# A change to a kernel

A Trainium2 kernel in raw Bass. Each change is traced through the code before it is run; then its result is given, and at the end why.

## The inputs

From the reference program:

~~~python
kernel_name = 'mk_recurrent_d1_jaxref_r8_d7aa6b'
~~~

The reference program's inputs, by name, type and shape:

~~~text
L0_attn_x: float32 [16, 512, 128]
L0_attn_conv_w: float32 [128, 1, 4]
L0_attn_conv_b: float32 [128]
L0_attn_W_r: float32 [128, 128]
L0_attn_b_r: float32 [128]
L0_attn_W_i: float32 [128, 128]
L0_attn_b_i: float32 [128]
L0_attn_log_a: float32 [128]
L0_attn_W_out: float32 [128, 128]
L0_attn_gamma: float32 [128]
L0_ffn_wqkv: float32 [2, 128, 1536]
L0_ffn_q_scale: float32 [2, 64]
L0_ffn_k_scale: float32 [2, 64]
L0_ffn_wo: float32 [2, 512, 128]
L0_ffn_ln_g: float32 [2, 128]
L0_ffn_ln_b: float32 [2, 128]
L0_ffn_w1: float32 [2, 128, 682]
L0_ffn_b1: float32 [2, 682]
L0_ffn_w2: float32 [2, 341, 128]
L0_ffn_b2: float32 [2, 128]
~~~

## The kernel

This version passes the check below.

~~~python
from contextlib import ExitStack
import numpy as np
import concourse.bass as bass
from concourse import mybir
F32 = mybir.dt.float32
BF16 = mybir.dt.bfloat16
ALU = mybir.AluOpType
ACT = mybir.ActivationFunctionType
AX = mybir.AxisListType.X
NB, L, D = 16, 512, 128
TPB = L // 128
NT = NB * TPB
DEPTH, HEADS, DH, WIN = 2, 8, 64, 64
INNER = HEADS * DH
HID = 341
CH = [(0, 128), (128, 128), (256, 85)]
LN_EPS = 1e-5
RMS_EPS = 1e-6
LN2 = 0.6931471805599453
class Queue:
    def __init__(self, sem):
        self.sem, self.items, self.count, self.seen, self.last = sem, [], 0, {}, None
    def wait(self, *toks):
        for t in toks:
            if t is not None and self.seen.get(id(t[0]), 0) < t[1]:
                self.seen[id(t[0])] = t[1]
                self.items.append(lambda e, t=t: e.wait_ge(t[0], t[1]))
    def put(self, ins):
        self.items.append(ins)
    def run(self, ins, *waits):
        self.wait(*waits)
        self.count += 1
        self.last = (self.sem, self.count)
        self.items.append(lambda e: ins(e).then_inc(self.sem, 1))
        return self.last
    def emit(self, e):
        for i in self.items:
            i(e)
class Dma:
    def __init__(self, sem):
        self.sem, self.count = sem, 0
    def start(self, q, out, in_, *waits):
        q.wait(*waits)
        self.count += 16
        q.put(lambda e: e.dma_start(out, in_).then_inc(self.sem, 16))
        return (self.sem, self.count)
def mm(out, lhsT, rhs, start=True, stop=True):
    return lambda e: e.matmul(out, lhsT, rhs, start=start, stop=stop, skip_group_check=True)
def tr(out, in_, ident):
    return lambda e: e.transpose(out, in_, ident)
def act(out, in_, f, **kw):
    return lambda e: e.activation(out, in_, f, **kw)
def tt(out, a, b, op):
    return lambda e: e.tensor_tensor(out, a, b, op)
def ts(out, a, s1, s2, op0, op1=None):
    if op1 is None:
        return lambda e: e.tensor_scalar(out, a, s1, None, op0)
    return lambda e: e.tensor_scalar(out, a, s1, s2, op0, op1)
def stt(out, a, s, b, op0, op1):
    return lambda e: e.scalar_tensor_tensor(out, a, s, b, op0, op1)
def cp(out, a):
    return lambda e: e.tensor_copy(out, a)
def zero(out, v=0.0):
    return lambda e: e.memset(out, v)
def program(nc, d, out):
    ctx = ExitStack()
    with ctx:
        def sb(name, shape, dt=F32):
            return ctx.enter_context(nc.sbuf_tensor(name, shape, dt))
        def sem(name):
            return ctx.enter_context(nc.semaphore(name))
        pe, sc, ve, po, sp = (Queue(sem(n)) for n in ("s_pe", "s_act", "s_dve", "s_pool", "s_sp"))
        X = sb("X", [128, NB * L])
        A = sb("A", [128, NB * L])
        B = sb("B", [128, NB * L])
        wqkv = sb("wqkv", [128, DEPTH, 3 * INNER])
        wo = sb("wo", [128, DEPTH, 4, 128])
        w1 = sb("w1", [128, DEPTH, 2 * HID])
        w2 = sb("w2", [128, DEPTH, 3, 128])
        wr = sb("wr", [128, 3, 128])
        tabl = sb("tabl", [128, 2, TPB, 2, DH])
        qks = sb("qks", [128, 2, DEPTH, 2, DH])
        cols = sb("cols", [128, 32])
        gam = sb("gam", [128, 128])
        idf = sb("idf", [128, 128])
        idb = sb("idb", [128, 128], BF16)
        avg = sb("avg", [128, 128])
        mask = sb("mask", [128, 2, 512], BF16)
        cst = sb("cst", [128, 8])
        ab = sb("ab", [128, 16])
        st = sb("st", [128, 4, 6])
        mv = sb("mv", [128, NT, 2])
        rst = sb("rst", [128, NT])
        ss = sb("ss", [128, 16])
        rr = sb("rr", [128, 16])
        nm = sb("nm", [128, 8])
        den = sb("den", [128, 8])
        rden = sb("rden", [128, 8])
        t1 = sb("t1", [128, 1024])
        t3 = sb("t3", [128, 1024])
        t2 = sb("t2", [128, 1024])
        P = sb("P", [128, 8, 128])
        PT = sb("PT", [128, 8, 128])
        qbd = sb("qbd", [128, 8, 128])
        kT = sb("kT", [128, 4, 64 + L])
        Vn = sb("Vn", [128, TPB, INNER])
        Vs = sb("Vs", [128, TPB, INNER])
        oT = sb("oT", [128, 4, L])
        hT = sb("hT", [128, 2, L])
        h2 = sb("h2", [128, L])
        sq = sb("sq", [128, L])
        rsd = sb("rsd", [128, L])
        ps = ctx.enter_context(nc.psum_tensor("ps", [128, 8, 512], F32))
        CB, BR, BI, LA, CW = (cols[:, i:i + 1] for i in range(5))
        cw = [cols[:, 4 + j:5 + j] for j in range(4)]
        def lcol(l, j):
            return cols[:, 8 + 9 * l + j:9 + 9 * l + j]
        one, eps_ln, eps_rms, ln2x8 = (cst[:, i:i + 1] for i in range(4))
        ld = Dma(sem("s_ld"))
        lw = Dma(sem("s_lw"))
        lt = Dma(sem("s_tab"))
        ring = [Dma(sem(f"s_x{i}")) for i in range(4)]
        xt = [t1[:, 0:512], t1[:, 512:1024], t2[:, 0:512], t2[:, 512:1024]]
        xd = d["x"].rearrange("b (t p) d -> b p t d", p=128)
        od = out.rearrange("b (t p) d -> b p t d", p=128)
        def load_x(b, *waits):
            return ring[b % 4].start(sp, xt[b % 4].rearrange("p (t d) -> p t d", t=TPB), xd[b], *waits)
        xtok = {}
        for b in range(4):
            xtok[b] = load_x(b)
        for t_, n in ((cols, "cols"), (idf, "idf"), (wr, "wr")):
            small = ld.start(sp, t_[:], d[n])
        for t_, n in ((wqkv, "wqkv"), (idb, "idb"), (mask, "mask"), (avg, "avg"), (wo, "wo"),
                      (w1, "w1"), (w2, "w2")):
            big = lw.start(sp, t_[:], d[n])
        big = lw.start(sp, gam[:], d["gamma"].partition_broadcast(128))
        for i, n in enumerate(("q_scale", "k_scale")):
            flat = d[n].rearrange("l e -> (l e)")
            big = lw.start(sp, qks[:, i, :, 0, :], d[n].partition_broadcast(128))
            big = lw.start(sp, qks[:, i, :, 1, 0:32], d[n][:, 32:64].partition_broadcast(128))
            big = lw.start(sp, qks[:, i, :, 1, 32:64], d[n][:, 0:32].partition_broadcast(128))
        for i, v in enumerate((1.0, LN_EPS, RMS_EPS, 8 * LN2)):
            ve.run(zero(cst[:, i:i + 1], v))
        ve.run(zero(qbd[:]))
        ve.run(zero(kT[:, :, 0:64]))
        ve.run(zero(Vs[0:64, 0, :]))
        ve.run(zero(hT[64:128, :, 0:1]))
        consts = ve.run(zero(h2[64:128, 0:1]))
        def barrier():
            toks = [q.last for q in (pe, sc, ve, po) if q.last]
            for q in (pe, sc, ve, po, sp):
                q.wait(*toks)
        sc.put(lambda e: e.preload_act_table_set("natural_log_exp_and_others"))
        sc.wait(consts)
        xn = [A[:, 0:512], A[:, 512:1024]]
        xn_free = {}
        for b in range(NB):
            xb = xt[b % 4].rearrange("p (t d) -> p t d", t=TPB)
            ve.wait(xtok[b])
            for t in range(TPB):
                k = ve.run(lambda e, t=t, xb=xb: e.bn_stats(st[:, t, :], xb[:, t, :]))
            ve.wait(k)
            for t in range(TPB):
                k = ve.run(lambda e, t=t, b=b: e.bn_aggr(mv[:, b * TPB + t, :], st[:, t, :]))
            r4 = rst[:, b * TPB:(b + 1) * TPB]
            k = sc.run(act(r4, mv[:, b * TPB:(b + 1) * TPB, 1], ACT.Ln, bias=eps_ln), k)
            k = sc.run(act(r4, r4, ACT.Exp, scale=-0.5), k)
            ve.wait(k, xn_free.get(b - 2))
            for t in range(TPB):
                n = b * TPB + t
                k = ve.run(ts(xn[b % 2][:, t * 128:(t + 1) * 128], xb[:, t, :], mv[:, n, 0:1], rst[:, n:n + 1],
                              ALU.subtract, ALU.mult))
            if b + 4 < NB:
                xtok[b + 4] = load_x(b + 4, k)
            pe.wait(k, small, xn_free.get(("ps", b - 2)))
            for t in range(TPB):
                k = pe.run(tr(ps[:, b % 2, t * 128:(t + 1) * 128], xn[b % 2][:, t * 128:(t + 1) * 128], idf[:]))
            xn_free[b] = k
            xn_free["ps", b] = sc.run(act(X[:, b * L:(b + 1) * L], ps[:, b % 2, :], ACT.Copy), k)
        barrier()
        ax, ez, u, dd, lnu, ru, la8 = (ab[:, i:i + 1] for i in range(7))
        nx, mx = ab[:, 7:8], ab[:, 8:9]
        k = ve.run(ts(nx, LA, -1.0, None, ALU.mult), small)
        k = ve.run(tt(ax, LA, nx, ALU.max), k)
        k = sc.run(act(ez, ax, ACT.Exp, scale=-1.0), k)
        k = ve.run(ts(u, ez, 1.0, None, ALU.add), k)
        k2 = sc.run(act(lnu, u, ACT.Ln), k)
        k = ve.run(ts(dd, u, -1.0, None, ALU.add), k)
        k = ve.run(tt(dd, ez, dd, ALU.subtract), k)
        ve.run(ts(mx, nx, 0.0, None, ALU.max))
        k = ve.run(lambda e: e.reciprocal(ru, u), k)
        k = ve.run(stt(dd, dd, ru, lnu, ALU.mult, ALU.add), k, k2)
        k = ve.run(tt(dd, dd, mx, ALU.add), k)
        la = ve.run(ts(la8, dd, -8.0, None, ALU.mult), k)
        xc = [t1[:, 0:512], t1[:, 512:1024]]
        it = [t2[:, 0:512], t2[:, 512:1024]]
        free = {}
        for b in range(NB):
            x = X[:, b * L:(b + 1) * L]
            y = xc[b % 2]
            k = ve.run(ts(y, x, cw[3], CB, ALU.mult, ALU.add), free.get(("pe", b - 2)))
            for s in (1, 2, 3):
                k = ve.run(stt(y[:, s:], x[:, :L - s], cw[3 - s], y[:, s:], ALU.mult, ALU.add), k)
            p0, p1 = 2 * (b % 2), 2 * (b % 2) + 1
            k1 = pe.run(mm(ps[:, p0, :], wr[:, 0, :], y), k, free.get(("r", b - 2)))
            k2 = pe.run(mm(ps[:, p1, :], wr[:, 1, :], y), free.get(("i", b - 2)))
            free["pe", b] = k2
            free["r", b] = sc.run(act(A[:, b * L:(b + 1) * L], ps[:, p0, :], ACT.Sigmoid, bias=BR), k1)
            k = sc.run(act(it[b % 2], ps[:, p1, :], ACT.Sigmoid, bias=BI), k2, free.get(("dv", b - 2)))
            free["i", b] = k
            free["dv", b] = ve.run(tt(B[:, b * L:(b + 1) * L], it[b % 2], y, ALU.mult), k)
        barrier()
        sc.put(lambda e: e.preload_act_table_set("natural_log_exp_and_others"))
        ea = {}
        for b in range(NB):
            a = A[:, b * L:(b + 1) * L]
            ea[b] = sc.run(act(a, a, ACT.Exp, scale=la8), la)
        w4 = [t1[:, 0:512], t1[:, 512:1024], t2[:, 0:512], t2[:, 512:1024]]
        sr, hs = {}, {}
        for b in range(NB):
            a, w = A[:, b * L:(b + 1) * L], w4[b % 4]
            k = po.run(tt(w, a, a, ALU.mult), ea[b], hs.get(("w", b - 4)))
            k = ve.run(ts(w, w, 1.0, -1.0, ALU.min, ALU.mult), k)
            k = sc.run(act(w, w, ACT.Sqrt, bias=one), k)
            bb = B[:, b * L:(b + 1) * L]
            k = ve.run(tt(bb, bb, w, ALU.mult), k)
            hs["w", b] = k
            hs[b] = ve.run(lambda e, a=a, bb=bb: e.tensor_tensor_scan(a, a, bb, 0.0, ALU.mult, ALU.add), k)
        barrier()
        sc.put(lambda e: e.preload_act_table_set("natural_log_exp_and_others"))
        free = {}
        for b in range(NB):
            a, w, bk = A[:, b * L:(b + 1) * L], w4[b % 4], b % 4
            pe.wait(hs[b], free.get(b - 4))
            for t in range(TPB):
                k = pe.run(mm(ps[:, bk, t * 128:(t + 1) * 128], a[:, t * 128:(t + 1) * 128], wr[:, 2, :]))
            k = sc.run(act(w, ps[:, bk, :], ACT.Square), k, free.get(("w", b - 4)))
            r4 = rst[:, b * TPB:(b + 1) * TPB]
            k = ve.run(lambda e, w=w, r4=r4: e.tensor_reduce(r4, w.rearrange("p (t d) -> p t d", t=TPB), AX, ALU.add), k)
            free["w", b] = k
            k = sc.run(act(r4, r4, ACT.Ln, scale=1.0 / D, bias=eps_rms), k)
            k = sc.run(act(r4, r4, ACT.Exp, scale=-0.5), k)
            ve.wait(k, big)
            for t in range(TPB):
                k = ve.run(stt(a[:, t * 128:(t + 1) * 128], ps[:, bk, t * 128:(t + 1) * 128],
                               rst[:, b * TPB + t:b * TPB + t + 1], gam[:], ALU.mult, ALU.mult))
            free[b] = k
        barrier()
        vs_lo = [Dma(sem(f"s_vl{t}")) for t in range(TPB)]
        vs_hi = [Dma(sem(f"s_vh{t}")) for t in range(TPB)]
        for l in range(DEPTH):
            sc.put(lambda e: e.preload_act_table_set("natural_log_exp_and_others"))
            tb = lt.start(sp, tabl[:], d["tab"])
            for i in range(2):
                for s in range(2):
                    k = ve.run(tt(tabl[:, i, :, s, :], tabl[:, i, :, s, :],
                                  qks[:, i, l, s, :].unsqueeze(1).to_broadcast([128, TPB, DH]), ALU.mult), big, tb)
            tabk = k
            T = {}
            tq = [t1, t3]
            def shift_in(b):
                x = X[:, b * L:(b + 1) * L]
                h = hT[:, b % 2, :]
                free = T.get(("vm", 4 * b - 5))
                ve.run(cp(h[0:64, :], x[0:64, :]), free, T.get(("x", b)))
                T["h", b] = ve.run(cp(h[64:128, 1:L], x[64:128, 0:L - 1]))
            def turn_qk(i):
                c0 = tq[i % 2][:]
                pe.wait(T["tn", i], T.get(("PT", i - 1)))
                for bank in (5, 6):
                    for c in range(4):
                        m = 4 * (bank - 5) + c
                        k = pe.run(tr(ps[:, bank, c * 128:(c + 1) * 128], c0[:, m * 128:(m + 1) * 128], idf[:]))
                    T["tp", i, bank] = k
                T["tqk", i] = k
            def keep_qk(i):
                t = i % TPB
                src = ps[:, 5, :].rearrange("p (g q) -> p g q", q=64)
                sc.run(act(qbd[0:64, :, 0:64], src[0:64], ACT.Copy), T["tp", i, 5], T.get(("sim", i - 1)))
                sc.run(act(qbd[64:128, :, 64:128], src[64:128], ACT.Copy))
                T["qk", i] = sc.run(act(kT[:, :, 64 + t * 128:64 + (t + 1) * 128],
                                        ps[:, 6, :].rearrange("p (c q) -> p c q", c=4), ACT.Copy), T["tp", i, 6])
            def qk_proj(i):
                b, t = divmod(i, TPB)
                h = hT[:, b % 2, t * 128:(t + 1) * 128]
                pe.wait(T["h", b], T.get(("t2", i - 1)), big)
                for n in range(2):
                    k = pe.run(mm(ps[:, n, :], h, wqkv[:, l, n * 512:(n + 1) * 512]))
                T["qkv", i] = k
            def square(i):
                s2 = t2[:].rearrange("p (h e) -> p h e", e=DH)
                s16 = ps[:, 0:2, :].rearrange("p i (h e) -> p (i h) e", e=DH)
                k = sc.run(act(s2, s16, ACT.Square), T["qkv", i], T.get(("add", i - 1)))
                k = ve.run(lambda e: e.tensor_reduce(ss[:], s2, AX, ALU.add), k, T.get(("rr", i - 1)))
                T["ss", i] = ve.run(ts(ss[:], ss[:], 1e-24, None, ALU.max), k)
            def rotate(i):
                t = i % TPB
                r1 = tq[i % 2]
                qk = ps[:, 0:2, :].rearrange("p i (h e) -> p i h e", e=DH)
                o1 = r1[:].rearrange("p (i h e) -> p i h e", i=2, e=DH)
                o2 = t2[:].rearrange("p (i h e) -> p i h e", i=2, e=DH)
                C = tabl[:, :, t, 0, :].unsqueeze(2).to_broadcast([128, 2, HEADS, DH])
                S = tabl[:, :, t, 1, :]
                ve.run(tt(o1, qk, C, ALU.mult), tabk, T.get(("tqk", i - 2)))
                for s in range(2):
                    k = ve.run(tt(o2[:, :, :, 32 * s:32 * s + 32], qk[:, :, :, 32 - 32 * s:64 - 32 * s],
                                  S[:, :, 32 * s:32 * s + 32].unsqueeze(2).to_broadcast([128, 2, HEADS, 32]), ALU.mult))
                T["t2", i] = k
                T["add", i] = po.run(tt(r1[:], r1[:], t2[:], ALU.add), k)
            def v_proj(i):
                b, t = divmod(i, TPB)
                h = hT[:, b % 2, t * 128:(t + 1) * 128]
                pe.wait(T["h", b], T.get(("v", i - 1)))
                T["vm", i] = pe.run(mm(ps[:, 2, :], h, wqkv[:, l, 1024:1536]))
            def keep_v(i):
                t = i % TPB
                T["v", i] = sc.run(act(Vn[:, t, :], ps[:, 2, :], ACT.Copy), T["vm", i], T.get(("av", i - 4)),
                                   T.get(("vs", i - 4)), T.get(("vslo", i - 3)))
                shift_v(i)
            def shift_v(i):
                t = i % TPB
                if t > 0:
                    T["vslo", i] = vs_lo[t].start(sp, Vs[0:64, t, :], Vn[64:128, t - 1, :], T["v", i], T.get(("av", i - 4)))
                T["vs", i] = vs_hi[t].start(sp, Vs[64:128, t, :], Vn[0:64, t, :], T["v", i], T.get(("av", i - 4)))
            def norm_rt(i):
                k = sc.run(act(rr[:], ss[:], ACT.Ln, scale=65536.0), T["ss", i], T.get(("tn", i - 1)))
                T["rr", i] = sc.run(act(rr[:], rr[:], ACT.Exp, scale=-0.5, bias=ln2x8), k)
            def scale_qk(i):
                v = tq[i % 2][:].rearrange("p (h e) -> p h e", e=DH)
                T["tn", i] = po.run(tt(v, v, rr[:].unsqueeze(2).to_broadcast([128, 16, DH]), ALU.mult),
                                    T["add", i], T["rr", i])
            def turn_p(i):
                pe.wait(T["pn", i], T.get(("qk", i + 1)))
                for g in range(8):
                    k = pe.run(tr(ps[:, 5 + g // 4, (g % 4) * 128:(g % 4 + 1) * 128], P[:, g, :], idf[:]))
                T["tp2", i] = k
            def keep_p(i):
                T["PT", i] = sc.run(act(PT[:], ps[:, 5:7, :].rearrange("p s (g q) -> p (s g) q", g=4), ACT.Copy),
                                    T["tp2", i], T.get(("av", i - 1)))
            def sims(i):
                t = i % TPB
                pe.wait(T["qk", i], T.get(("e", i - 1)))
                for s in range(2):
                    pe.put(mm(ps[:, 3 + s, :], idb[:], mask[:, min(t, 1), :], True, False))
                    for c in (2 * s, 2 * s + 1):
                        for w in range(2):
                            g = 2 * c + w
                            k0 = t * 128 + w * 64
                            k = pe.run(mm(ps[:, 3 + s, (g % 4) * 128:(g % 4 + 1) * 128], qbd[:, g, :],
                                          kT[:, c, k0:k0 + 128], False, True))
                T["sim", i] = k
            def row_max(i):
                S8 = ps[:, 3:5, :].rearrange("p s (g k) -> p (s g) k", g=4)
                T["nm", i] = ve.run(lambda e: e.tensor_reduce(nm[:], S8, AX, ALU.max, negate=True),
                                    T["sim", i], T.get(("e", i - 1)))
            def exps(i):
                sc.wait(T["nm", i], T.get(("tp2", i - 1)), T.get(("pn", i - 1)))
                for g in range(8):
                    k = sc.run(act(P[:, g, :], ps[:, 3 + g // 4, (g % 4) * 128:(g % 4 + 1) * 128], ACT.Exp,
                                   bias=nm[:, g:g + 1], accum_out=den[:, g:g + 1]))
                T["e", i] = k
            def normalise(i):
                k = ve.run(lambda e: e.reciprocal(rden[:], den[:]), T["e", i])
                T["pn", i] = ve.run(tt(P[:], P[:], rden[:].unsqueeze(2).to_broadcast([128, 8, 128]), ALU.mult), k)
            def attend(i):
                b, t = divmod(i, TPB)
                pe.wait(T["PT", i], T["v", i], T["vs", i], T.get(("vslo", i)), T.get(("o", i - 1)), T.get("misc"))
                for c in range(4):
                    for w in range(2):
                        for hh in range(2):
                            V = Vn if w else Vs
                            h = 2 * c + hh
                            k = pe.run(mm(ps[64 * hh:64 * hh + 64, 7, c * 128 + w * 64:c * 128 + w * 64 + 64],
                                          V[:, t, h * DH:(h + 1) * DH], PT[:, 2 * c + w, 64 * hh:64 * hh + 64]))
                T["av", i] = k
            def keep_o(i):
                b, t = divmod(i, TPB)
                T["o", i] = sc.run(act(oT[:, :, t * 128:(t + 1) * 128],
                                       ps[:, 7, :].rearrange("p (c q) -> p c q", c=4), ACT.Copy),
                                   T["av", i], T.get(("wo", b - 1)))
            def proj(b):
                pe.wait(T["o", 4 * b + 3])
                for c in range(4):
                    k = pe.run(mm(ps[:, 7, :], wo[:, l, c, :], oT[:, c, :], c == 0, c == 3))
                T["wo", b] = k
                x = X[:, b * L:(b + 1) * L]
                k = ve.run(tt(x, ps[:, 7, :], x, ALU.add), k)
                T["misc"] = k
                ve.run(cp(h2[0:64, :], x[0:64, :]), k, T.get(("hn", b - 1)))
                T["h2", b] = ve.run(cp(h2[64:128, 1:L], x[64:128, 0:L - 1]))
            def mean(b):
                k = pe.run(mm(ps[:, 7, :], avg[:], h2[:]), T["h2", b], T["o", min(4 * b + 4, NT - 1)])
                T["misc"] = T["hc", b] = ve.run(tt(sq[:], h2[:], ps[:, 7, :], ALU.subtract), k, T.get(("hn", b - 1)))
                T["sq", b] = sc.run(act(rsd[:], sq[:], ACT.Square), T["hc", b], T.get(("hn", b - 1)))
            def var(b):
                l9 = lcol(l, 0), lcol(l, 1)
                k = pe.run(mm(ps[:, 7, :], avg[:], rsd[:]), T["sq", b], T["o", min(4 * b + 5, NT - 1)])
                k = sc.run(act(rsd[:], ps[:, 7, :], ACT.Ln, bias=eps_ln), k)
                T["misc"] = k
                k = sc.run(act(rsd[:], rsd[:], ACT.Exp, scale=-0.5), k)
                hn = B[:, b * L:(b + 1) * L]
                k = ve.run(tt(hn, sq[:], rsd[:], ALU.mult), k)
                T["hn", b] = ve.run(ts(hn, hn, l9[0], l9[1], ALU.mult, ALU.add), k)
            shift_in(0)
            for i in range(NT + 9):
                j, n = i - 2, i - 3
                if 0 <= j < NT:
                    turn_qk(j)
                    keep_qk(j)
                if i >= 7 and (i - 7) % 4 == 0 and (i - 7) // 4 < NB:
                    proj((i - 7) // 4)
                if i >= 8 and (i - 8) % 4 == 0 and (i - 8) // 4 < NB:
                    mean((i - 8) // 4)
                if i >= 9 and (i - 9) % 4 == 0 and (i - 9) // 4 < NB:
                    var((i - 9) // 4)
                if i < NT:
                    qk_proj(i)
                    square(i)
                    norm_rt(i)
                if 0 <= j < NT:
                    sims(j)
                    row_max(j)
                if i < NT:
                    rotate(i)
                    scale_qk(i)
                if 0 <= n < NT:
                    turn_p(n)
                    keep_p(n)
                if 0 <= j < NT:
                    exps(j)
                    normalise(j)
                if i < NT:
                    v_proj(i)
                    keep_v(i)
                    if i % TPB == 2 and i // TPB + 1 < NB:
                        shift_in(i // TPB + 1)
                if 0 <= n < NT:
                    attend(n)
                    keep_o(n)
            barrier()
            gl = [t1[:, 0:512], t1[:, 512:1024], t2[:, 0:512]]
            hh = [P[:].rearrange("p g q -> p (g q)"), PT[:].rearrange("p g q -> p (g q)")]
            hx = [[hh[0][:, 0:512], hh[0][:, 512:1024], t2[:, 512:1024]],
                  [hh[1][:, 0:512], hh[1][:, 512:1024], rsd[:]]]
            U = {}
            for b in range(NB + 1):
                if b < NB:
                    hn = B[:, b * L:(b + 1) * L]
                    for j, (o, n) in enumerate(CH):
                        kg = pe.run(mm(ps[0:n, 3 + j, :], w1[:, l, HID + o:HID + o + n], hn), U.get(("g", j)))
                        ka = pe.run(mm(ps[0:n, j, :], w1[:, l, o:o + n], hn), U.get(("a", j)))
                        U["g", j] = sc.run(act(gl[j][0:n, :], ps[0:n, 3 + j, :], ACT.Gelu,
                                               bias=lcol(l, 6 + j)[0:n, :]), kg, U.get(("a", j)))
                        U["a", j] = ve.run(stt(hx[b % 2][j][0:n, :], ps[0:n, j, :], lcol(l, 3 + j)[0:n, :],
                                               gl[j][0:n, :], ALU.add, ALU.mult), ka, U["g", j], U.get(("y", b - 2)))
                        U["h", b] = U["a", j]
                if b >= 1:
                    c = b - 1
                    pe.wait(U["h", c], U.get(("x", c - 2)))
                    for j, (o, n) in enumerate(CH):
                        k = pe.run(mm(ps[:, 6 + c % 2, :], w2[0:n, l, j, :], hx[c % 2][j][0:n, :], j == 0, j == 2))
                    U["y", c] = k
                    x = X[:, c * L:(c + 1) * L]
                    U["x", c] = ve.run(stt(x, ps[:, 6 + c % 2, :], lcol(l, 2), x, ALU.add, ALU.add), k)
            barrier()
        st_out = [Dma(sem(f"s_o{i}")) for i in range(4)]
        last, fr, ot = {}, {}, {}
        for b in range(4):
            xtok[b] = load_x(b)
        gs = [P[:].rearrange("p g q -> p (g q)")[:, 0:512], P[:].rearrange("p g q -> p (g q)")[:, 512:1024],
              PT[:].rearrange("p g q -> p (g q)")[:, 0:512], PT[:].rearrange("p g q -> p (g q)")[:, 512:1024]]
        for b in range(NB):
            x, s, g, bk = X[:, b * L:(b + 1) * L], A[:, b * L:(b + 1) * L], gs[b % 4], b % 4
            pe.wait(fr.get(b - 4))
            for t in range(TPB):
                k = pe.run(tr(ps[:, bk, t * 128:(t + 1) * 128], x[:, t * 128:(t + 1) * 128], idf[:]))
            fr[b] = k = sc.run(act(g, ps[:, bk, :], ACT.Silu), k, ot.get(b - 4))
            k = ve.run(tt(g, g, s, ALU.mult), k)
            k = ve.run(tt(g, g, xt[b % 4], ALU.add), k, xtok[b])
            ot[b] = st_out[bk].start(sp, od[b], g.rearrange("p (t d) -> p t d", t=TPB), k)
            last[bk] = ot[b]
            if b + 4 < NB:
                xtok[b + 4] = load_x(b + 4, k)
        sp.wait(*last.values())
        block = ctx.enter_context(nc.Block())
        @block.tensor
        def _(e):
            pe.emit(e)
        @block.scalar
        def _(e):
            sc.emit(e)
        @block.vector
        def _(e):
            ve.emit(e)
        @block.gpsimd
        def _(e):
            po.emit(e)
        @block.sync
        def _(e):
            sp.emit(e)
def constants():
    f = np.float32
    half = np.arange(0, DH, 2, dtype=f)
    inv = (f(1.0) / np.power(f(10000.0), half / f(DH), dtype=f)).astype(f)
    t = np.arange(L, dtype=f)
    fr = (t[:, None] * inv[None, :]).astype(f)
    fr = np.concatenate([fr, fr], -1).astype(np.float64)
    base = (half + f(0.4 * DH)) / f(1.4 * DH)
    power = (t - f(L // 2)) / f(WIN // 2)
    scale = np.power(base[None, :].astype(np.float64), power[:, None].astype(np.float64))
    scale = np.concatenate([scale, scale], -1)
    cos, sin = np.cos(fr), np.sin(fr)
    sgn = np.concatenate([-np.ones(32), np.ones(32)])[None, :]
    tab = np.stack([np.stack([8 * cos * scale, 8 * sin * scale * sgn], 1),
                    np.stack([cos / scale, sin / scale * sgn], 1)], 0)
    tab = tab.reshape(2, TPB, 128, 2, DH).transpose(2, 0, 1, 3, 4).astype(f)
    q = np.arange(64)[:, None]
    k = np.arange(128)[None, :]
    ok = (k >= q) & (k <= q + 64)
    first = ok & (k >= 64)
    mask = np.zeros((2, 2, 64, 2, 2, 128), f)
    for v in range(2):
        for w in range(2):
            good = first if (v == 0 and w == 0) else ok
            mask[v, :, :, :, w, :] = np.where(good, 0.0, -1e30)[None, :, None, :]
    mask = mask.reshape(2, 128, 512).transpose(1, 0, 2)
    eye = np.eye(128, dtype=f)
    return tab, mask, eye
def kernel(**inputs):
    import ml_dtypes
    import concourse.bacc as bacc
    from concourse.bass_utils import run_bass_kernel_spmd as run
    a = {n.split("_", 2)[2]: np.ascontiguousarray(v) for n, v in inputs.items()}
    tab, mask, eye = constants()
    cols = np.zeros((128, 32), np.float32)
    cols[:, 0], cols[:, 1], cols[:, 2], cols[:, 3] = a["conv_b"], a["b_r"], a["b_i"], a["log_a"]
    cols[:, 4:8] = a["conv_w"][:, 0, :]
    w2 = np.zeros((128, DEPTH, 3, 128), np.float32)
    for l in range(DEPTH):
        c = cols[:, 8 + 9 * l:17 + 9 * l]
        c[:, 0], c[:, 1], c[:, 2] = a["ln_g"][l], a["ln_b"][l], a["b2"][l]
        for j, (o, n) in enumerate(CH):
            c[:n, 3 + j] = a["b1"][l, o:o + n]
            c[:n, 6 + j] = a["b1"][l, HID + o:HID + o + n]
            w2[:n, l, j, :] = a["w2"][l, o:o + n, :]
    feed = {
        "x": a["x"], "cols": cols, "idf": eye, "idb": eye.astype(ml_dtypes.bfloat16),
        "mask": mask.astype(ml_dtypes.bfloat16), "avg": np.full((128, 128), 1.0 / D, np.float32), "tab": tab,
        "wr": np.stack([a["W_r"].T, a["W_i"].T, a["W_out"].T], 1),
        "wqkv": a["wqkv"].transpose(1, 0, 2), "w1": a["w1"].transpose(1, 0, 2), "w2": w2,
        "wo": a["wo"].reshape(DEPTH, 4, 128, 128).transpose(2, 0, 1, 3),
        "gamma": a["gamma"], "q_scale": a["q_scale"], "k_scale": a["k_scale"],
    }
    feed = {n: np.ascontiguousarray(v) for n, v in feed.items()}
    nc = bacc.Bacc("TRN2", target_bir_lowering=False, num_devices=1)
    d = {n: nc.dram_tensor(f"in_{n}", v.shape, mybir.dt.from_np(v.dtype), kind="ExternalInput").ap() for n, v in feed.items()}
    out = nc.dram_tensor("out_0", (NB, L, D), F32, kind="ExternalOutput").ap()
    program(nc, d, out)
    r = run(nc, [{f"in_{n}": v for n, v in feed.items()}], core_ids=[0])
    return r.results[0]["out_0"]
~~~

## The check

Each version is built for the chip and then run in the instruction-level simulator with its race detector on. The run must end, and the outputs must be finite and agree with the reference within bounds. A version can fail by a data race, a semaphore race, a deadlock, NaN or inf, wrong values, a read of memory that it has not written, or a refusal by the build. The simulator fills memory that was never written with NaN and refuses most reads of bytes that still belong to an earlier tile. The race detector takes semaphore waits and drains, with what follows from them, as order. Queue order serves between TensorE's matmuls and transposes, except in the row-tile case below; on another engine it does not order a compute instruction's write after an earlier compute instruction's read, whatever the distance. It also counts as data races, when nothing orders them, two engines on one PSUM bank and 32-partition quadrant, reads included; two matmuls from different row tiles of one tiling mode into one bank and quadrant; and two Pool instructions in which different Q7 cores both read or both write the same 16 partitions, the cores being counted from each operand's start partition. A wait on an engine's compute instruction covers its earlier compute instructions. Most reads of SBUF or PSUM bytes last written under another tensor's name are refused, padding included.

## Change 1, to the kernel above

~~~diff
--- before.py
+++ after.py
@@ -258,6 +258,10 @@
             tabk = k
             T = {}
             tq = [t1, t3]
+            def vbank(i):
+                return 2 if i % 2 else 7
+            def obank(i):
+                return vbank(i + 4)
             def shift_in(b):
                 x = X[:, b * L:(b + 1) * L]
                 h = hT[:, b % 2, :]
@@ -277,9 +281,10 @@
                 t = i % TPB
                 src = ps[:, 5, :].rearrange("p (g q) -> p g q", q=64)
                 sc.run(act(qbd[0:64, :, 0:64], src[0:64], ACT.Copy), T["tp", i, 5], T.get(("sim", i - 1)))
-                sc.run(act(qbd[64:128, :, 64:128], src[64:128], ACT.Copy))
-                T["qk", i] = sc.run(act(kT[:, :, 64 + t * 128:64 + (t + 1) * 128],
-                                        ps[:, 6, :].rearrange("p (c q) -> p c q", c=4), ACT.Copy), T["tp", i, 6])
+                T["qk", i] = sc.run(act(qbd[64:128, :, 64:128], src[64:128], ACT.Copy))
+                T["kt", i] = ve.run(cp(kT[:, :, 64 + t * 128:64 + (t + 1) * 128],
+                                       ps[:, 6, :].rearrange("p (c q) -> p c q", c=4)), T["tp", i, 6],
+                                    T.get(("sim", i - 1)))
             def qk_proj(i):
                 b, t = divmod(i, TPB)
                 h = hT[:, b % 2, t * 128:(t + 1) * 128]
@@ -310,11 +315,11 @@
             def v_proj(i):
                 b, t = divmod(i, TPB)
                 h = hT[:, b % 2, t * 128:(t + 1) * 128]
-                pe.wait(T["h", b], T.get(("v", i - 1)))
-                T["vm", i] = pe.run(mm(ps[:, 2, :], h, wqkv[:, l, 1024:1536]))
+                pe.wait(T["h", b], T.get(("v", i - 1)), T.get(("o", i - 4)))
+                T["vm", i] = pe.run(mm(ps[:, vbank(i), :], h, wqkv[:, l, 1024:1536]))
             def keep_v(i):
                 t = i % TPB
-                T["v", i] = sc.run(act(Vn[:, t, :], ps[:, 2, :], ACT.Copy), T["vm", i], T.get(("av", i - 4)),
+                T["v", i] = sc.run(act(Vn[:, t, :], ps[:, vbank(i), :], ACT.Copy), T["vm", i], T.get(("av", i - 4)),
                                    T.get(("vs", i - 4)), T.get(("vslo", i - 3)))
                 shift_v(i)
             def shift_v(i):
@@ -330,7 +335,7 @@
                 T["tn", i] = po.run(tt(v, v, rr[:].unsqueeze(2).to_broadcast([128, 16, DH]), ALU.mult),
                                     T["add", i], T["rr", i])
             def turn_p(i):
-                pe.wait(T["pn", i], T.get(("qk", i + 1)))
+                pe.wait(T["pn", i], T.get(("qk", i + 1)), T.get(("kt", i + 1)))
                 for g in range(8):
                     k = pe.run(tr(ps[:, 5 + g // 4, (g % 4) * 128:(g % 4 + 1) * 128], P[:, g, :], idf[:]))
                 T["tp2", i] = k
@@ -339,7 +344,7 @@
                                     T["tp2", i], T.get(("av", i - 1)))
             def sims(i):
                 t = i % TPB
-                pe.wait(T["qk", i], T.get(("e", i - 1)))
+                pe.wait(T["qk", i], T["kt", i], T.get(("e", i - 1)))
                 for s in range(2):
                     pe.put(mm(ps[:, 3 + s, :], idb[:], mask[:, min(t, 1), :], True, False))
                     for c in (2 * s, 2 * s + 1):
@@ -364,38 +369,40 @@
                 T["pn", i] = ve.run(tt(P[:], P[:], rden[:].unsqueeze(2).to_broadcast([128, 8, 128]), ALU.mult), k)
             def attend(i):
                 b, t = divmod(i, TPB)
-                pe.wait(T["PT", i], T["v", i], T["vs", i], T.get(("vslo", i)), T.get(("o", i - 1)), T.get("misc"))
+                pe.wait(T["PT", i], T["v", i], T["vs", i], T.get(("vslo", i)), T.get(("o", i - 1)), T.get(("v", i + 2)), T.get("misc"))
                 for c in range(4):
                     for w in range(2):
                         for hh in range(2):
                             V = Vn if w else Vs
                             h = 2 * c + hh
-                            k = pe.run(mm(ps[64 * hh:64 * hh + 64, 7, c * 128 + w * 64:c * 128 + w * 64 + 64],
+                            k = pe.run(mm(ps[64 * hh:64 * hh + 64, obank(i), c * 128 + w * 64:c * 128 + w * 64 + 64],
                                           V[:, t, h * DH:(h + 1) * DH], PT[:, 2 * c + w, 64 * hh:64 * hh + 64]))
                 T["av", i] = k
             def keep_o(i):
                 b, t = divmod(i, TPB)
                 T["o", i] = sc.run(act(oT[:, :, t * 128:(t + 1) * 128],
-                                       ps[:, 7, :].rearrange("p (c q) -> p c q", c=4), ACT.Copy),
+                                       ps[:, obank(i), :].rearrange("p (c q) -> p c q", c=4), ACT.Copy),
                                    T["av", i], T.get(("wo", b - 1)))
-            def proj(b):
-                pe.wait(T["o", 4 * b + 3])
+            def proj(b, z):
+                pe.wait(T["o", 4 * b + 3], T.get(("v", min(z + 2, NT - 1))))
                 for c in range(4):
-                    k = pe.run(mm(ps[:, 7, :], wo[:, l, c, :], oT[:, c, :], c == 0, c == 3))
+                    k = pe.run(mm(ps[:, obank(z), :], wo[:, l, c, :], oT[:, c, :], c == 0, c == 3))
                 T["wo", b] = k
                 x = X[:, b * L:(b + 1) * L]
-                k = ve.run(tt(x, ps[:, 7, :], x, ALU.add), k)
+                k = ve.run(tt(x, ps[:, obank(z), :], x, ALU.add), k)
                 T["misc"] = k
                 ve.run(cp(h2[0:64, :], x[0:64, :]), k, T.get(("hn", b - 1)))
                 T["h2", b] = ve.run(cp(h2[64:128, 1:L], x[64:128, 0:L - 1]))
-            def mean(b):
-                k = pe.run(mm(ps[:, 7, :], avg[:], h2[:]), T["h2", b], T["o", min(4 * b + 4, NT - 1)])
-                T["misc"] = T["hc", b] = ve.run(tt(sq[:], h2[:], ps[:, 7, :], ALU.subtract), k, T.get(("hn", b - 1)))
+            def mean(b, z):
+                k = pe.run(mm(ps[:, obank(z), :], avg[:], h2[:]), T["h2", b], T.get(("v", min(z + 2, NT - 1))),
+                           T.get(("o", min(z - 2, NT - 1))))
+                T["misc"] = T["hc", b] = ve.run(tt(sq[:], h2[:], ps[:, obank(z), :], ALU.subtract), k, T.get(("hn", b - 1)))
                 T["sq", b] = sc.run(act(rsd[:], sq[:], ACT.Square), T["hc", b], T.get(("hn", b - 1)))
-            def var(b):
+            def var(b, z):
                 l9 = lcol(l, 0), lcol(l, 1)
-                k = pe.run(mm(ps[:, 7, :], avg[:], rsd[:]), T["sq", b], T["o", min(4 * b + 5, NT - 1)])
-                k = sc.run(act(rsd[:], ps[:, 7, :], ACT.Ln, bias=eps_ln), k)
+                k = pe.run(mm(ps[:, obank(z), :], avg[:], rsd[:]), T["sq", b], T.get(("v", min(z + 2, NT - 1))),
+                           T.get(("o", min(z - 2, NT - 1))), T["misc"])
+                k = sc.run(act(rsd[:], ps[:, obank(z), :], ACT.Ln, bias=eps_ln), k)
                 T["misc"] = k
                 k = sc.run(act(rsd[:], rsd[:], ACT.Exp, scale=-0.5), k)
                 hn = B[:, b * L:(b + 1) * L]
@@ -407,16 +414,24 @@
                 if 0 <= j < NT:
                     turn_qk(j)
                     keep_qk(j)
-                if i >= 7 and (i - 7) % 4 == 0 and (i - 7) // 4 < NB:
-                    proj((i - 7) // 4)
-                if i >= 8 and (i - 8) % 4 == 0 and (i - 8) // 4 < NB:
-                    mean((i - 8) // 4)
-                if i >= 9 and (i - 9) % 4 == 0 and (i - 9) // 4 < NB:
-                    var((i - 9) // 4)
+                if 0 <= n < NT:
+                    normalise(n)
+                if 0 <= i - 1 < NT:
+                    keep_v(i - 1)
+                if 0 <= n - 1 < NT:
+                    keep_o(n - 1)
                 if i < NT:
                     qk_proj(i)
                     square(i)
                     norm_rt(i)
+                    if i % TPB == 2 and i // TPB + 1 < NB:
+                        shift_in(i // TPB + 1)
+                if i >= 7 and (i - 7) % 4 == 0 and (i - 7) // 4 < NB:
+                    proj((i - 7) // 4, n)
+                if i >= 8 and (i - 8) % 4 == 0 and (i - 8) // 4 < NB:
+                    mean((i - 8) // 4, n)
+                if i >= 9 and (i - 9) % 4 == 0 and (i - 9) // 4 < NB:
+                    var((i - 9) // 4, n)
                 if 0 <= j < NT:
                     sims(j)
                     row_max(j)
@@ -428,15 +443,10 @@
                     keep_p(n)
                 if 0 <= j < NT:
                     exps(j)
-                    normalise(j)
                 if i < NT:
                     v_proj(i)
-                    keep_v(i)
-                    if i % TPB == 2 and i // TPB + 1 < NB:
-                        shift_in(i // TPB + 1)
                 if 0 <= n < NT:
                     attend(n)
-                    keep_o(n)
             barrier()
             gl = [t1[:, 0:512], t1[:, 512:1024], t2[:, 0:512]]
             hh = [P[:].rearrange("p g q -> p (g q)"), PT[:].rearrange("p g q -> p (g q)")]
~~~

### Trace

1. The hunks, in order.
- `vbank(i)`: bank 2 for odd i, bank 7 for even i. `obank(i) = vbank(i + 4)`, which has the same parity as i.
- `keep_qk`: the copy of bank 6 into `kT` moves to VectorE under a new token `kt`; `qk` now marks the second `qbd` copy.
- `v_proj` and `keep_v` use `vbank(i)`; `v_proj` gains a wait on `o, i-4`.
- `turn_p` gains `kt, i+1`; `sims` gains `kt, i`.
- `attend` and `keep_o` use `obank(i)`; `attend` gains `v, i+2`.
- `proj`, `mean` and `var` take `z` and use `obank(z)`, with new waits on `v` and `o`.
- Loop order: `normalise(n)`, `keep_v(i-1)` and `keep_o(n-1)` move to the top of a trip; `shift_in` follows `norm_rt`; `proj`, `mean`, `var` follow with `z = n`.

2. Banks per trip, with `n = i - 3`. `v_proj(i)` writes `vbank(i)` and `attend(i-3)` writes `obank(i-3) = vbank(i+1)`, so they differ within a trip. Trip 3: `v_proj(3)` bank 2, `attend(0)` bank 7. Trip 4: `keep_v(3)` reads 2, `keep_o(0)` reads 7, `v_proj(4)` writes 7, `attend(1)` writes 2.

3. Can `v_proj(i)` overwrite an unread bank? Its bank was last written by `attend(i-4)`, and `keep_o(i-4)` is recorded at the top of trip i. The line `T.get(("o", i - 4))` finds that token and closes it. For trips 0 to 3: `v_proj(2)` reuses bank 7 after `keep_v(0)`, and its wait on `v, 1` covers the earlier ScalarE copy. `proj`, `mean` and `var` at trip i-1 also use `vbank(i)`. Their readers set `T["misc"]`, which `attend(i-4)` waited for earlier on the TensorE queue, so that access is ordered too.

4. Can `attend(n)` overwrite an unread bank? At trip i it writes `vbank(i-1)`, last filled by `v_proj(i-1)` and read by `keep_v(i-1)`. Since `n + 2 = i - 1`, the wait `T.get(("v", i + 2))` names that read, recorded at the top of the same trip. At the end, `attend(63)` runs at trip 66 into bank 2, last filled by `attend(61)`; the wait on `o, 62` covers `keep_o(61)`. Every `attend` matmul has `start=True` and accumulates nothing.

5. `proj(0, 4)` at trip 7 writes `obank(4)` = bank 7. Previous user: `v_proj(6)`, read by `keep_v(6)`, and `v, min(z+2, 63)` = `v, 6` names it. `T["o", 3]` exists because `keep_o(3)` runs at the top of trip 7. `attend(4)` then waits on `misc`, the VectorE add that reads bank 7. `keep_o(4)` at trip 8 overwrites `oT` slot 0 behind `wo, 0`. `mean(0, 5)` at trip 8 uses bank 2 behind `v, 7`; `var(0, 6)` at trip 9 uses bank 7 behind `v, 8`.

6. The last batch, trips 64 to 69.
- Trip 67: `proj(15, 64)` writes bank 7, last filled by `attend(62)`; its wait on `o, 63` covers `keep_o(62)`.
- Trip 68: `mean(15, 65)` writes bank 2, last filled by `attend(63)`; `min(63, 63)` gives `o, 63`, its reader.
- Trip 69: `var(15, 66)` writes bank 7, last read by the VectorE add of `proj(15)`; `T["misc"]` is now `hc, 15`, later on VectorE, which covers the add.
- `var(14, 62)` at trip 65 writes bank 7, filled by `attend(60)` at trip 63 was `obank(60)` = 7, then by `v_proj`? Trip 64 has no `v_proj`, so `attend(60)` is the last writer, and `o, 60` names its reader.

7. `Vn` and `Vs`, now that `keep_v(m)` is recorded at the top of trip m+1. It waits `av, m-4`, recorded at trip m-1, and `vs, m-4`, `vslo, m-3`, recorded at trips m-3 and m-2. All three exist. `attend(n)` at trip n+3 reads slot `n % 4`; the next writer `keep_v(n+4)` comes at trip n+5 behind `av, n`. `keep_v(63)` is reached at trip 64.

8. The `kT` copy on VectorE: one PSUM input, fp32 SBUF output, which is legal. In `keep_qk`, bank 5 is read by ScalarE and bank 6 by VectorE, so its copies on the two engines share no bank. `sims(j)` waits `kt, j`. The write is held off earlier `sims` reads by `sim, i-1`. `turn_p(n)` at trip i overwrites banks 5 and 6 behind `qk, n+1` and `kt, n+1`, recorded that trip. For n = 63 neither exists; the last reader of the two banks is then `keep_p(62)`, and `attend(62)` waited `PT, 62` earlier on TensorE. `turn_qk(j)` waits `PT, j-1`: at trip i, `keep_p(i-3)` is recorded later in the trip, so the token is absent, and the last reader is `keep_p(i-4)`. `attend(i-4)` waited `PT, i-4` at the end of trip i-1 on the same queue, which orders it.

9. Does moving `normalise` break `P`, `den` or `rden`? `exps(i-3)` ran at trip i-1, `normalise(i-3)` waits `e`, `turn_p(n)` finds `pn, n`. `exps(j)` waits `tp2, j-1` and `pn, j-1`, both recorded earlier in the trip. The reciprocal rewrites `rden` after the previous multiply read it; its wait on `e, n` follows from `exps(n)` waiting `pn, n-1`, which orders the pair.

10. `shift_in(b)` at trip 4b-2 writes `hT[:, b % 2]`, last read by batch b-2, whose final `v_proj` is index 4b-5, recorded at trip 4b-5. `T.get(("vm", 4 * b - 5))` names it and covers the earlier `qk_proj` matmuls. It reads `X` of batch b long before `proj(b)` at trip 4b+7, and TensorE's wait on `h, b` orders that read before the projection and its add.

11. Is `t2` left unordered between `square` and `rotate`? The Trainium skill, on "PSUM — Partial Sum Buffer", counts two engines reading one bank and quadrant as a collision, so banks 0 and 1 matter as well. `rotate(i)` reads them on VectorE after the reduce of `square(i)`, which waited on the ScalarE `Square`. `o2` overwrites `t2` after that reduce read it; the `max` on `ss` waits on the reduce with `k`, and it still sits before `rotate` in the VectorE queue.

12. `sq`, `rsd`, `h2`: `mean` writes behind `hn, b-1`; `var`'s `Ln` overwrites `rsd` behind its own matmul. `h2` is rewritten behind `hn, b-1`, which follows `mean(b-1)`'s matmul and subtract.

13. Deadlock: each token is recorded before it is waited on, and each queue emits in recording order, so no cycle forms. Every indexed `T[...]` lookup above exists, `T["misc"]` in `var` included. The `barrier()` omits DMA tokens, but each `vs` and `vslo` was waited by `attend` on TensorE.

14. Forecast: no fault was found, so a pass is expected. The riskiest new access is `v_proj(i)` writing the bank that `attend(i-4)` filled, closed by `T.get(("o", i - 4))`; next is `var(15, 66)` on bank 7, closed by `T["misc"]`.

Verdict before the run: it passes the check (chance of passing: 85 in 100).

### Result

The version passed the check.

## Why change 1 passed

A near version failed with a data race:

~~~text
RaceCondition: Single-core race (core 0)
READ(rsd) without proper synchronization with prior op WRITE(rsd) which is Activation instruction #1234, but this READ is only synchronized with Activation instructions through #1233.
Prior Instruction I-10092 : ACT Activation wait:S[s_act]>=1233 out=[dt.float32@rsd_set:[[512, 128], [1, 512]]] in=[dt.float32@rsd_set:[[512, 128], [1, 512]], 0, -0.5, 0] func=ActivationFunctionType.Exp  update:S[s_act]++1
[cut]
~~~

From that version to this one:

~~~diff
--- before.py
+++ after.py
@@ -448,5 +448,4 @@
                 if 0 <= n < NT:
                     attend(n)
-            var(NB - 1, NT + 6)
             barrier()
             gl = [t1[:, 0:512], t1[:, 512:1024], t2[:, 0:512]]
~~~

The tight spot shown by the near run is `rsd`, which holds two things in turn. `mean` writes squares into it, the matmul `mm(ps[:, obank(z), :], avg[:], rsd[:])` in `var` reads them, then `Ln` and `Exp` overwrite it. The deciding rule comes from the message: a read needs proper synchronization, here a semaphore wait, that covers the last write. The matmul's wait on `T["sq", b]` does that only if `var(b)` runs once after `mean(b)`. The guard `(i - 9) % 4 == 0 and (i - 9) // 4 < NB` inside `range(NT + 9)` gives exactly one call per batch, the last being `var(15, 66)` at trip 69.

The near version added `var(NB - 1, NT + 6)`, a second call for batch 15. ScalarE runs 162 counted instructions before the layers, then 16 × 64 + 3 × 16 = 1072 in layer 0, which totals 1234. So #1234 (I-10092) is the `Exp` of `var(15, 66)` and #1233 its `Ln`. The second call's newest ScalarE wait is `T["misc"]`, set at that `Ln`, which matches "through #1233". The printed lines do not name the reader, but the repeated matmul is the only read of `rsd` in the added call whose waits stop at #1233; its `Exp` and its VectorE multiply wait on later ScalarE instructions. In the earlier kernel and this version, the next `Square` waits `hn, b-1` and the matmul waits on it. With the race closed, the repeat would still average inverse deviations instead of squares (not run).

The trace in hindsight. The forecast was right. Step 6 decided it: it ran trips 64 to 69 and placed `var(15, 66)` inside the loop, which is why the passing version needs no trailing call. Steps 3 to 5 closed the alternation of banks 2 and 7. Two statements were false without harming the forecast. Step 4 says the bank of `attend(n)` was last filled by `v_proj(i-1)`, but from trip 7 on, in three trips of four, `proj`, `mean` or `var` fills it earlier in the same trip, and the wait on `misc` closes that. Step 7 says all three tokens exist, but `vslo, m-3` is absent when `m % 4 == 3`, because `shift_v` starts no such DMA for slot 0; no `vs_lo` DMA reads `Vn` slot 3, so no wait is needed. Step 12 covered the writes to `rsd` but did not state which wait orders the `var` matmul's read of it; that wait is `T["sq", b]`. The `T["misc"]` wait credited in steps 6 and 14 is also implied by `T["sq", 15]`, whose `Square` waited `hc, 15`. No step rested on left-out lines or a guess. The pass confirms the orderings for the race detector and settles nothing about the chip.

To carry over. When stages of a hand-pipelined loop are moved or a tail call is added, count the trips to confirm that each stage runs once per batch, the last included. For a buffer rewritten in place, check that the token a reader waits on marks the last write and not an earlier instruction of the same stage.
